# A change to a kernel

A Trainium2 kernel in raw Bass. Each change is traced through the code before it is run; then its result is given, and at the end why.

## The inputs

From the reference program:

~~~python
kernel_name = 'mk_cond_seq_d2_seqx_r4_1e7ce3'
~~~

The reference program's inputs, by name, type and shape:

~~~text
x: float32 [8, 256, 256]
cond_1024: float32 [8, 256]
mask_BxSxSx11_ik0: int32 [8, 256, 256, 11]
L0_cond_W_self: float32 [256, 512]
L0_cond_b_self: float32 [256]
L0_cond_w_bias: float32 [11]
L0_cond_b_bias: float32 []
L0_cond_Wq: float32 [2, 256, 256]
L0_cond_bq: float32 [2, 256]
L0_cond_Wk: float32 [2, 256, 256]
L0_cond_bk: float32 [2, 256]
L0_cond_Wout: float32 [2, 16, 16, 256]
L0_cond_bout: float32 [2, 256]
L1_cond_Wm: float32 [256, 1536]
L1_cond_bm: float32 [1536]
L1_cond_Lam_re: float32 [64]
L1_cond_Lam_im: float32 [64]
L1_cond_B_re: float32 [64, 256]
L1_cond_B_im: float32 [64, 256]
L1_cond_C_re: float32 [256, 64]
L1_cond_C_im: float32 [256, 64]
L1_cond_D_diag: float32 [256]
L1_cond_log_step: float32 [64]
L1_cond_Wc: float32 [256, 512]
L1_cond_bc: float32 [512]
L1_cond_W1: float32 [256, 1024]
L1_cond_b1: float32 [1024]
L1_cond_W2: float32 [1024, 256]
L1_cond_b2: float32 [256]
~~~

## The kernel

This version passes the check below. Parts that the changes do not touch are left out, as marked.

~~~python
from contextlib import ExitStack
import numpy as np
import concourse.bass as bass
from concourse import mybir
F32 = mybir.dt.float32
F32R = mybir.dt.float32r
I32 = mybir.dt.int32
ALU = mybir.AluOpType
ACT = mybir.ActivationFunctionType
AX_X = mybir.AxisListType.X
P = 128
B = 8
N = 256
F = 256
KT = F // P
NT = N // P
D = 2
H = 16
G = F // H
M = 20
L = 11
HM = H * M
HB = P // G
CH = 6
CR = CH * M
CHUNK_HEAD = (0, 6, 10)
CHUNK_COLS = ((0, 96), (96, 192), (192, 256))
NC = len(CHUNK_HEAD)
KV = B * M
GB = 4
GR = GB * M
S = 64
FF = 4 * F
FT = FF // P
NEG = -9000000000000000.0
EPS = 1e-5
ROUND = 12582912.0
TWO_PI = 6.283185307179586
# ... lines 39 to 44 left out
SIN_SCALE = 6.2831845
C_ID = 0
C_REP = C_ID + P
C_VMASK = C_REP + D * HM
C_KMASK = C_VMASK + F
C_BSEL = C_KMASK + HB
C_KVSEL = C_BSEL + B
C_GSEL = C_KVSEL + KV
C_TIME = C_GSEL + GB * CR
C_SIGN = C_TIME + N
C_ROW = C_SIGN + 1
C_ONE = C_ROW + P
C_BIASROW = C_ONE + P
C_END = C_BIASROW + 1
# ... lines 59 to 89 left out
def build(nc, dram):
    ctx = ExitStack()
    with ctx:
        def sb(name, shape, dt=F32):
            return ctx.enter_context(nc.sbuf_tensor(name, shape, dt))
        def sem(name):
            return ctx.enter_context(nc.semaphore(name))
        def f32(ap):
            return ap.bitcast(F32)
# ... lines 99 to 112 left out
        gl_h, gl_l = sb("gl_h", [P, FT, N], F32R), sb("gl_l", [P, FT, N], F32R)
# ... lines 114 to 116 left out
        w2_h, w2_l = sb("w2_h", [P, FT, F], F32R), sb("w2_l", [P, FT, F], F32R)
        NMOD = 8 * KT
        late = sb("late", [P, KT * NMOD * P])
        wmod = late[:, :].rearrange("p (k n) -> p k n", k=KT)
        gl = late[:, 0:FT * N].rearrange("p (k n) -> p k n", n=N)
        aT, cz, ffT, y2_even = (late[:, (FT + 2 * k) * N:(FT + 2 * k + 2) * N].rearrange("p (k n) -> p k n", n=N)
                                for k in range(4))
        condT = sb("condT", [P, KT, P])
        rows = sb("rows", [1, F + D * F])
        bq = sb("bq", [P, D * KT])
# ... lines 127 to 179 left out
        cur_g = sb("cur_g", [P, 4])
# ... lines 181 to 184 left out
        half, eps = sb("half", [P, NT]), sb("eps", [P, NT])
        mrs = sb("mrs", [P, 2, NT])
        ln = sb("ln", [P, 2, NT, F])
        y2 = y2_even, sb("y2_odd", [P, NT, F])
        uT = sb("uT", [P, KT, N])
        gdu = sb("gdu", [P, KT, N])
        bu = sb("bu", [P, 2, N])
# ... lines 192 to 195 left out
        res = sb("res", [P, NT, F])
        ps = ctx.enter_context(nc.psum_tensor("ps", [P, 8, 512], F32))
        ROWS, FEAT, SCORE, PROB, B6, B7 = 0, 1, 2, 4, 6, 7
        def bank(n, *dims):
            size = int(np.prod(dims))
            return ps[:, n, 0:size] if len(dims) == 1 else ps[:, n, 0:size].rearrange(
                "p (a b) -> p a b", a=dims[0])
# ... lines 203 to 232 left out
        scored, maxed, shifted_s, exped, summed, inverted, probs_ready = (sem(n) for n in (
            "scored", "maxed", "shifted_ready", "exped", "summed", "inverted", "probs_ready"))
# ... lines 235 to 240 left out
        u_ready, gdu_ready, bu_ready, bu_turned, zin_s, z_s, cz_s, c_ready, a_ready, at_ready = (sem(n) for n in (
            "u_ready", "gdu_ready", "bu_ready", "bu_turned", "scan_input", "scanned", "z_turned",
            "c_ready", "a_ready", "at_ready"))
        y2_ready, m_ready, m_hs, m_ls, h_ready, gelu_s, gl_hs, gl_ls = (sem(n) for n in (
            "y2_ready", "m_ready", "m_h_ready", "m_l_ready", "h_ready", "gelu_done", "gelu_h_ready",
            "gelu_l_ready"))
        ff_ready, ff_copied, fft_ready, res_ready = (sem(n) for n in (
            "ff_ready", "ff_copied", "fft_ready", "res_ready"))
        block = ctx.enter_context(nc.Block())
        GIVEN = 1
        def waited(eng, signal, value):
            if not (isinstance(value, int) and value <= 0):
                eng.wait_ge(signal, value)
        def stepper(eng, chain):
            count = {}
            def step(ins, signal=chain):
                count[signal.name] = count.get(signal.name, 0) + 1
                ins.then_inc(signal, 1)
                eng.wait_ge(signal, count[signal.name])
            return step
        def all_turns(eng, turn):
            turn(1, 0, None, 1)
            with eng.Fori(0, B - 3, 2) as i:
                turn(i + 2, i + 1, i, 0)
                turn(i + 3, i + 2, i + 1, 1)
            turn(None, B - 1, B - 2, 0)
            turn(None, None, B - 1, 1)
        @block.sync
        def _(sp):
            def load_xT(u):
                waited(sp, x_low, u)
                sp.dma_start(xT[:], dram["xT"][bass.ds(u, 1)].rearrange("b p k n -> (b p) k n")).then_inc(s_xT, 16)
            def load_adj(u):
                waited(sp, counted, u)
                waited(sp, label_floats, u)
                sp.dma_start(adj[:], dram["adj"][bass.ds(u, 1)].rearrange("b p t l -> (b p) t l")).then_inc(s_adj, 16)
            def load_x(u):
                waited(sp, y_ready, u)
                sp.dma_start(x[:], dram["x"][bass.ds(u, 1)].rearrange("b (t p) f -> p (b t) f", p=P)).then_inc(s_x, 16)
            def store(u):
                sp.wait_ge(res_ready, GIVEN + u + 1)
                sp.dma_start(dram["out"][bass.ds(u, 1)].rearrange("b (t p) f -> p (b t) f", p=P), res[:]).then_inc(s_out, 16)
            for signal, count in ((ff_copied, KT), (ff_ready, KT), (res_ready, 1), (s_out, 16)):
                sp.sem_inc(signal, GIVEN * count)
            for name in ("wself", "xkv", "wk"):
                sp.dma_start(parts[name][0][:], dram[name]).then_inc(loaded[name], 16)
            load_xT(0)
            sp.dma_start(const[:], dram["const"]).then_inc(s_const, 16)
            for name in ("wq", "wout"):
                sp.dma_start(parts[name][0][:], dram[name]).then_inc(loaded[name], 16)
            load_adj(0)
            load_x(0)
            sp.dma_start(wmod[:], dram["wmod"]).then_inc(s_wmod, 16)
            for name, before in (("w1", "wq"), ("w2", "wout")):
                sp.wait_ge(low, at[before])
                if name == "w2":
                    sp.wait_ge(cond_ready, 1)
                sp.dma_start(parts[name][0][:], dram[name]).then_inc(loaded[name], 16)
            for u in (1, 2):
                load_xT(u)
                load_adj(u)
                load_x(u)
            with sp.Fori(0, B - 3) as i:
                load_xT(i + 3)
                load_adj(i + 3)
                load_x(i + 3)
                store(i)
            for u in range(B - 3, B):
                store(u)
            sp.wait_ge(s_out, 16 * (GIVEN + B))
        @block.gpsimd
        def _(pool):
            step = stepper(pool, s5_step)
            def exp_steps(out, v, t):
# ... lines 315 to 326 left out
                step(pool.tensor_tensor(out, q, sci[:].bitcast(F32), ALU.mult))
            def x_parts(u):
                pool.wait_ge(x_high, u + 1)
                pool.tensor_tensor(x_l[:], xT[:], f32(x_h[:]), ALU.subtract).then_inc(x_low, 1)
            def label_weights(u):
                pool.wait_ge(label_floats, u + 1)
                pool.tensor_tensor(weighed[:], weighed[:], wbias[:].unsqueeze(1).broadcast_to([P, NT * D * M, L]),
                                   ALU.mult).then_inc(label_weighed, 1)
            def key_blocks(u):
                waited(pool, scored, NT * u)
                keys = kh[:, :, bass.ds(u * M, M)]
                pool.tensor_tensor(kbd[:], keys.unsqueeze(2).broadcast_to([P, D * KT, HB, M]),
                                   const[:, C_KMASK:C_KMASK + HB].unsqueeze(1).unsqueeze(3)
                                   .broadcast_to([P, D * KT, HB, M]), ALU.mult).then_inc(kbd_ready, 1)
            def value_blocks(u):
                waited(pool, attended, u)
                pool.tensor_copy(vbd[0:CR, :, :].rearrange("p d f -> p (d f)"),
                                 vo_all[0:CR, bass.ds(u, 1), :].rearrange("p b f -> p (b f)")).then_inc(vbd_ready, 1)
            def probabilities(u, t):
                pool.wait_ge(inverted, NT * u + t + 1)
                pool.tensor_tensor(soft[:, t], soft[:, t], srec[:, t].unsqueeze(2).broadcast_to([P, D * H, M]),
                                   ALU.mult).then_inc(probs_ready, 1)
            def rstd_of(u, k):
                pool.wait_ge(mv_s[k], NT * u + NT)
                pool.tensor_tensor(veps[:, k], mv[:, k, :, 1], eps[:], ALU.add).then_inc(veps_s[k], 1)
                pool.wait_ge(veps_s[k], u + 1)
                pool.tensor_tensor(rstd[:, k], veps[:, k], half[:], ALU.pow).then_inc(rstd_s[k], 1)
                pool.wait_ge(rstd_s[k], u + 1)
                pool.tensor_tensor(mrs[:, k], mv[:, k, :, 0], rstd[:, k], ALU.mult).then_inc(mrs_s[k], 1)
            def take_s5_params(u):
                waited(pool, a_ready, KT * u)
                pool.tensor_copy(cur_a[:], par_a[:, bass.ds(u, 1), :].rearrange("p b k -> p (b k)")).then_inc(cur_a_s, 1)
            def take_mlp_params(u):
                waited(pool, m_ready, KT * u)
                pool.tensor_copy(cur_f[:], par_f[:, bass.ds(u, 1), 0:4].rearrange("p b k -> p (b k)")).then_inc(cur_f_s, 1)
            def take_gate(u):
                pool.wait_ge(ff_copied, KT * (GIVEN + u))
                pool.tensor_copy(cur_g[:], par_f[:, bass.ds(u, 1), 4:8].rearrange("p b k -> p (b k)")).then_inc(cur_g_s, 1)
            def skip_term(u):
                pool.wait_ge(u_ready, KT * u + KT)
                pool.tensor_tensor(gdu[:], uT[:], cur_a[:, 6:6 + KT].unsqueeze(2).broadcast_to([P, KT, N]), ALU.mult)\
                    .then_inc(gdu_ready, 1)
            def mlp_low_part(name):
                whole, part_h, part_l = parts[name]
                pool.wait_ge(high, at[name])
                pool.tensor_tensor(part_l[:], whole[:], f32(part_h[:]), ALU.subtract).then_inc(low_mlp, 1)
            def turn(ua, ub, uc, odd):
                if ub is not None:
                    take_s5_params(ub)
                if ua is not None:
                    x_parts(ua)
                if ub is not None:
                    take_mlp_params(ub)
                if uc is not None:
                    take_gate(uc)
                if ua is not None:
                    key_blocks(ua)
                if ub is not None:
                    skip_term(ub)
                if ua is not None:
                    label_weights(ua)
                    value_blocks(ua)
                if uc is None:
                    mlp_low_part("w1")
                if ua is not None:
                    probabilities(ua, 0)
                    probabilities(ua, 1)
                if ub is not None:
                    rstd_of(ub, 1)
                if ua is not None:
                    rstd_of(ua, 0)
                if uc is None:
                    mlp_low_part("w2")
# ... lines 400 to 425 left out
            T = lambda k: tb[:, k, :]
# ... lines 427 to 475 left out
            probabilities(0, 0)
            probabilities(0, 1)
            rstd_of(0, 0)
            pool.wait_ge(params_step, 11)
            all_turns(pool, turn)
        @block.scalar
        def _(act):
            def tokens_high(u):
                act.wait_ge(s_xT, 16 * u + 16)
                waited(act, feat_ready, u)
                act.activation(x_h[:], xT[:], ACT.Copy).then_inc(x_high, 1)
            def label_float(u):
                act.wait_ge(s_adj, 16 * u + 16)
                waited(act, label_sums, u)
                act.activation(weighed[:], adj[:], ACT.Copy).then_inc(label_floats, 1)
            def features_high(u):
                act.wait_ge(feat_ready, u + 1)
                act.activation(sf_h[:], bank(FEAT, KT, N), ACT.Copy).then_inc(feat_h, 1)
            def queries(u, d):
                act.wait_ge(q_ready, D * u + d + 1)
                for k in range(KT):
                    act.activation(qT[:, d, k], bank(ROWS + d, KT, N)[:, k], ACT.Identity,
                                   bias=bq[:, d * KT + k:d * KT + k + 1]).then_inc(q_copied, 1)
            def additive(u):
                act.wait_ge(addt_ready, u + 1)
                act.activation(addT[:], bank(PROB + 1, NT, P), ACT.Copy).then_inc(addt_copied, 1)
            def exponentials(u, t):
                act.wait_ge(shifted_s, NT * u + t + 1)
                act.activation(soft[:, t], soft[:, t], ACT.Exp).then_inc(exped, 1)
            def transposed(u, t):
                act.wait_ge(pt_ready, NT * u + t + 1)
                act.activation(pT[0:CR, t], ps[0:CR, PROB:PROB + D, 0:NC * P], ACT.Copy).then_inc(pt_copied, 1)
            def s5_input(u):
                act.wait_ge(lnt_ready[0], u + 1)
                act.wait_ge(cur_a_s, u + 1)
                for k in range(KT):
                    act.activation(uT[:, k], bank(B6, KT, N)[:, k], ACT.Identity, bias=cur_a[:, 2 + k:3 + k],
                                   scale=cur_a[:, k:k + 1]).then_inc(u_ready, 1)
            def mlp_input(u):
                act.wait_ge(lnt_ready[1], u + 1)
                act.wait_ge(cur_f_s, u + 1)
                waited(act, m_ls, u)
                for k in range(KT):
                    act.activation(mt[:, k], bank(B6, KT, N)[:, k], ACT.Identity, bias=cur_f[:, 2 + k:3 + k],
                                   scale=cur_f[:, k:k + 1]).then_inc(m_ready, 1)
            def gelus(u, q):
                act.wait_ge(h_ready, FT // 2 * u + q + 1)
                if q == 0:
                    act.wait_ge(ff_ready, KT * (GIVEN + u))
                for k in (2 * q, 2 * q + 1):
                    act.activation(gl[:, k], bank((PROB, B7)[q % 2], 2, N)[:, k % 2], ACT.Gelu_apprx_tanh,
                                   bias=b12[:, k:k + 1]).then_inc(gelu_s, 1)
                act.wait_ge(gelu_s, FT * u + 2 * q + 2)
                act.activation(gl_h[:, 2 * q:2 * q + 2], gl[:, 2 * q:2 * q + 2], ACT.Copy).then_inc(gl_hs, 1)
            def mlp_output(u):
                act.wait_ge(cur_g_s, u + 1)
                for k in range(KT):
                    act.wait_ge(ff_ready, KT * (GIVEN + u) + k + 1)
                    act.activation(ffT[:, k], ps[:, (B7, ROWS)[k], 0:N], ACT.Identity, bias=cur_g[:, 2 + k:3 + k],
                                   scale=cur_g[:, k:k + 1]).then_inc(ff_copied, 1)
            def turn(ua, ub, uc, odd):
                if ua is not None:
                    tokens_high(ua)
                if uc is not None:
                    gelus(uc, 0)
                if ub is not None:
                    s5_input(ub)
                if uc is not None:
                    gelus(uc, 1)
                if ua is not None:
                    features_high(ua)
                    label_float(ua)
                    queries(ua, 0)
                    queries(ua, 1)
                if uc is not None:
                    gelus(uc, 2)
                else:
                    high_part("w1")
                if ua is not None:
                    additive(ua)
                if uc is not None:
                    gelus(uc, 3)
                if ua is not None:
                    exponentials(ua, 0)
                    exponentials(ua, 1)
                    transposed(ua, 0)
                if ub is not None:
                    mlp_input(ub)
                if ua is not None:
                    transposed(ua, 1)
                if uc is not None:
                    mlp_output(uc)
                else:
                    high_part("w2")
            def high_part(name):
                whole, part_h, _ = parts[name]
                act.wait_ge(loaded[name], 16)
                act.activation(part_h[:], whole[:], ACT.Copy).then_inc(high, 1)
            act.dma_start(wselfq[:], dram["wselfq"]).then_inc(s_wselfq, 16)
            act.wait_ge(cleared, 1)
# ... lines 576 to 599 left out
            for d in range(D):
                act.wait_ge(kh_ready, d + 1)
                for k in range(KT):
                    act.activation(kh[:, d * KT + k], bank(SCORE + 1 + d, KT, KV)[:, k], ACT.Identity,
                                   bias=bk[:, d * KT + k:d * KT + k + 1]).then_inc(kh_copied, 1)
            high_part("wout")
            features_high(0)
# ... lines 607 to 609 left out
            for g in range(B // GB):
                act.wait_ge(vo_ready, g + 1)
                act.activation(vo_h[0:GR, g], ps[0:GR, (PROB, SCORE)[g], :], ACT.Copy).then_inc(vo_hs, 1)
            additive(0)
            act.wait_ge(turns, 2)
# ... lines 615 to 618 left out
            act.wait_ge(bwt_ready, 1)
            act.activation(bwT[:].rearrange("p k s q -> p (k s q)"), ps[:, 7, :], ACT.Copy).then_inc(bwt_copied, 1)
            transposed(0, 0)
            transposed(0, 1)
            all_turns(act, turn)
        @block.tensor
        def _(pe):
            def three(out, wh, wl, xh, xl, first, last):
                pe.matmul(out, wh, xh, start=first, stop=False, skip_group_check=True)
                pe.matmul(out, wh, xl, start=False, stop=False, skip_group_check=True)
                return pe.matmul(out, wl, xh, start=False, stop=last, skip_group_check=True)
            def rowsums(u):
                pe.wait_ge(x_high, u + 1)
                pe.wait_ge(x_low, u + 1)
                waited(pe, q_copied, D * KT * u)
                for k in range(KT):
                    for part in (x_h, x_l):
                        last = pe.matmul(bank(ROWS, N), ones_r[:], part[:, k], start=k == 0 and part is x_h,
                                         stop=k == KT - 1 and part is x_l)
                last.then_inc(row_sums, 1)
            def features(u):
                waited(pe, y_ready, u)
                for f in range(KT):
                    out, cols = bank(FEAT, KT, N)[:, f], slice(f * P, (f + 1) * P)
# ... lines 643 to 648 left out
            def queries(u, d):
                if d == 0:
                    pe.wait_ge(feat_h, u + 1)
                    pe.wait_ge(feat_l, u + 1)
                for f in range(KT):
                    cols = slice(d * F + f * P, d * F + (f + 1) * P)
                    for k in range(KT):
                        last = three(bank(ROWS + d, KT, N)[:, f], wq_h[:, k, cols], wq_l[:, k, cols],
                                     sf_h[:, k], sf_l[:, k], k == 0, k == KT - 1)
                last.then_inc(q_ready, 1)
            def additive(u):
                pe.wait_ge(add_ready, 2 * u + 2)
                waited(pe, pt_copied, NT * u)
                for t in range(NT):
                    last = pe.transpose(bank(PROB + 1, NT, P)[:, t], addn[:, t].rearrange("p d m -> p (d m)"), ident)
                last.then_inc(addt_ready, 1)
            def scores(u, t):
                if t == 0:
                    pe.wait_ge(kbd_ready, u + 1)
                    pe.wait_ge(q_copied, D * KT * (u + 1))
                    pe.wait_ge(addt_copied, u + 1)
                waited(pe, shifted_s, NT * u + t)
                rows_t = slice(t * P, (t + 1) * P)
                for d in range(D):
                    out = ps[:, SCORE + d, 0:HM]
                    pe.matmul(out, addT[:, t], rep_r[:, d], start=True, stop=False, skip_group_check=True)
                    for k in range(KT):
                        last = pe.matmul(out[:, k * HB * M:(k + 1) * HB * M], qT[:, d, k, rows_t],
                                         kbd[:, d * KT + k].rearrange("p h m -> p (h m)"), start=False,
                                         stop=k == KT - 1, skip_group_check=True)
                last.then_inc(scored, 1)
            def prob_transposes(u, t):
                pe.wait_ge(probs_ready, NT * u + t + 1)
                waited(pe, pt_copied, NT * u + t)
                if t == 0:
                    waited(pe, gelu_s, FT * (u - 1) - 2)
                for d in range(D):
                    rows_of = soft[:, t, d * H:(d + 1) * H].rearrange("p h m -> p (h m)")
                    for c, h in enumerate(CHUNK_HEAD):
                        last = pe.transpose(ps[0:CR, PROB + d, c * P:(c + 1) * P],
                                            rows_of[:, h * M:h * M + CR], ident)
                last.then_inc(pt_ready, 1)
            def own_features(u):
                for t in range(NT):
                    rows_t = slice(t * P, (t + 1) * P)
                    for k in range(KT):
                        out = ps[:, FEAT, t * F + k * P:t * F + (k + 1) * P]
                        pe.matmul(out, sf_h[:, k, rows_t], ident_r[:], start=t == 0 and k == 0, stop=False,
                                  skip_group_check=True)
                        pe.matmul(out, sf_l[:, k, rows_t], ident_r[:], start=False, stop=False,
                                  skip_group_check=True)
            def attend(u, t):
                if t == 0:
                    pe.wait_ge(vbd_ready, u + 1)
                pe.wait_ge(pt_copied, NT * u + t + 1)
                for d in range(D):
                    for c, (lo, hi) in enumerate(CHUNK_COLS):
                        last = pe.matmul(ps[:, FEAT, t * F + lo:t * F + hi], pT[0:CR, t, d, c * P:(c + 1) * P],
                                         vbd[0:CR, d, lo:hi], start=False,
                                         stop=t == NT - 1 and d == D - 1 and c == NC - 1, skip_group_check=True)
                if t == NT - 1:
                    last.then_inc(attended, 1)
            def ln_transposes(u, n):
                pe.wait_ge(ln_s[n], NT * u + NT)
                if n == 0:
                    waited(pe, m_ready, KT * u)
                for t in range(NT):
                    for k in range(KT):
                        last = pe.transpose(bank(B6, KT, N)[:, k, t * P:(t + 1) * P],
                                            ln[:, n, t, k * P:(k + 1) * P], ident)
                last.then_inc(lnt_ready[n], 1)
            def s5_in(u):
                pe.wait_ge(u_ready, KT * u + KT)
                for s in range(2):
                    for k in range(KT):
                        last = pe.matmul(bank(B6, 2, N)[:, s], bwT[:, k, s], uT[:, k], start=k == 0,
                                         stop=k == KT - 1)
                last.then_inc(bu_ready, 1)
# ... lines 727 to 733 left out
            def s5_transposes(u):
                pe.wait_ge(a_ready, KT * (u + 1))
                for t in range(NT):
                    for k in range(KT):
                        last = pe.transpose(bank(B6, NT, F)[:, t, k * P:(k + 1) * P],
                                            aT[:, k, t * P:(t + 1) * P], ident)
                last.then_inc(at_ready, 1)
            def mlp_up(u, q):
                if q == 0:
                    pe.wait_ge(m_hs, u + 1)
                    pe.wait_ge(m_ls, u + 1)
                if q == 1:
                    pe.wait_ge(res_ready, GIVEN + u)
                if q >= 2:
                    pe.wait_ge(gelu_s, FT * u + 2 * q - 2)
                for j in range(2):
                    cols = slice((2 * q + j) * P, (2 * q + j + 1) * P)
                    for k in range(KT):
                        last = three(bank((PROB, B7)[q % 2], 2, N)[:, j], w1_h[:, k, cols],
                                     w1_l[:, k, cols], m_h[:, k], m_l[:, k], k == 0, k == KT - 1)
                last.then_inc(h_ready, 1)
            def mlp_down(u, q):
                if q == 0:
                    pe.wait_ge(gelu_s, FT * u + FT)
                pe.wait_ge(gl_hs, FT // 2 * u + q + 1)
                pe.wait_ge(gl_ls, FT // 2 * u + q + 1)
                for f in range(KT):
                    cols = slice(f * P, (f + 1) * P)
                    for k in (2 * q, 2 * q + 1):
                        last = three(ps[:, (B7, ROWS)[f], 0:N], w2_h[:, k, cols], w2_l[:, k, cols], gl_h[:, k],
                                     gl_l[:, k], k == 0, k == FT - 1)
                    if q == FT // 2 - 1:
                        last.then_inc(ff_ready, 1)
            def mlp_transposes(u):
                for k in range(KT):
                    pe.wait_ge(ff_copied, KT * (GIVEN + u) + k + 1)
                    for t in range(NT):
                        last = pe.transpose(bank(B7, NT, F)[:, t, k * P:(k + 1) * P],
                                            ffT[:, k, t * P:(t + 1) * P], ident)
                last.then_inc(fft_ready, 1)
            def turn(ua, ub, uc, odd):
                if uc is not None:
                    mlp_up(uc, 0)
                if ub is not None:
                    ln_transposes(ub, 0)
                if uc is not None:
                    mlp_up(uc, 1)
                if ua is not None:
                    rowsums(ua)
                    features(ua)
                if ub is not None:
                    s5_in(ub)
                if ua is not None:
                    queries(ua, 0)
                    queries(ua, 1)
                if uc is not None:
                    mlp_up(uc, 2)
                if ua is not None:
                    additive(ua)
                if uc is not None:
                    mlp_up(uc, 3)
                if ua is not None:
                    scores(ua, 0)
                if ub is not None:
                    s5_out(ub)
                if ua is not None:
                    scores(ua, 1)
                if ub is not None:
                    s5_transposes(ub)
                if ua is not None:
                    own_features(ua)
                if uc is not None:
                    mlp_down(uc, 0)
                if ua is not None:
                    prob_transposes(ua, 0)
                if uc is not None:
                    mlp_down(uc, 1)
                if ub is not None:
                    ln_transposes(ub, 1)
                if ua is not None:
                    prob_transposes(ua, 1)
                    attend(ua, 0)
                if uc is not None:
                    mlp_down(uc, 2)
                if ua is not None:
                    attend(ua, 1)
                if uc is not None:
                    mlp_down(uc, 3)
                    mlp_transposes(uc)
                else:
                    pe.wait_ge(high, at["w2"])
                    pe.wait_ge(low_mlp, 2)
# ... lines 826 to 888 left out
                    .then_inc(vo_spread, 1)
            pe.wait_ge(kh_copied, D * KT)
            scores(0, 0)
            own_features(0)
            scores(0, 1)
            pe.wait_ge(bw_ready, 2)
            pe.wait_ge(vo_masked, B)
            for k in range(KT):
# ... lines 897 to 915 left out
        def _(dve):
            def nonzero(u):
                dve.wait_ge(row_sums, u + 1)
                dve.tensor_scalar(nz[0:64], ps[0:64, ROWS, 0:N], 0.0, const[0:64, bass.ds(u + C_BSEL, 1)],
                                  ALU.not_equal, ALU.mult).then_inc(nz_ready, 1)
            def features_low(u):
                dve.wait_ge(feat_h, u + 1)
                dve.tensor_tensor(sf_l[:], bank(FEAT, KT, N), f32(sf_h[:]), ALU.subtract).then_inc(feat_l, 1)
            def label_counts(u):
                dve.wait_ge(s_adj, 16 * u + 16)
                dve.tensor_reduce(count[:], adj[:], AX_X, ALU.add).then_inc(counted, 1)
            def label_biases(u):
# ... lines 928 to 936 left out
                dve.wait_ge(label_add, 2 * u + 2)
                waited(dve, addt_ready, u)
                dve.tensor_copy(addn[:, :, :, 0:M].bitcast(F32R), addv[:]).then_inc(add_ready, 1)
                dve.wait_ge(add_ready, 2 * u + 1)
                dve.tensor_tensor(addn[:, :, :, M:2 * M].bitcast(F32R), addv[:], addn[:, :, :, 0:M],
                                  ALU.subtract).then_inc(add_ready, 1)
            def shift(u, t):
                dve.wait_ge(scored, NT * u + t + 1)
                s = ps[:, SCORE:SCORE + D, 0:HM].rearrange("p d (h m) -> p d h m", m=M)
                dve.tensor_reduce(smax[:, t].rearrange("p (d h) -> p d h", d=D), s, AX_X, ALU.max).then_inc(maxed, 1)
                dve.wait_ge(maxed, NT * u + t + 1)
                dve.tensor_tensor(soft[:, t].rearrange("p (d h) m -> p d h m", d=D), s,
                                  smax[:, t].rearrange("p (d h) -> p d h", d=D).unsqueeze(3)
                                  .broadcast_to([P, D, H, M]), ALU.subtract).then_inc(shifted_s, 1)
            def sums(u, t):
                dve.wait_ge(exped, NT * u + t + 1)
                dve.tensor_reduce(ssum[:, t], soft[:, t], AX_X, ALU.add).then_inc(summed, 1)
                dve.wait_ge(summed, NT * u + t + 1)
                dve.reciprocal(srec[:, t], ssum[:, t]).then_inc(inverted, 1)
            def residual(u):
                dve.wait_ge(attended, u + 1)
                dve.wait_ge(s_x, 16 * u + 16)
                dve.scalar_tensor_tensor(out=y[:], in0=bank(FEAT, NT, F), scalar=0.0, in1=x[:], op0=ALU.max,
                                         op1=ALU.add).then_inc(y_ready, 1)
            def statistics(u, n, odd=0):
                v = (y, y2[odd])[n]
                dve.wait_ge((y_ready, y2_ready)[n], u + 1)
                for t in range(NT):
                    dve.bn_stats(st[:, n, t], v[:, t]).then_inc(stats_s[n], 1)
            def aggregate(u, n, op):
                dve.wait_ge(stats_s[n], NT * u + NT)
                op()
                for t in range(NT):
                    dve.bn_aggr(mv[:, n, t], st[:, n, t]).then_inc(mv_s[n], 1)
            def normalize(u, n, odd=0):
                v = (y, y2[odd])[n]
                dve.wait_ge(mrs_s[n], u + 1)
                for t in range(NT):
                    dve.tensor_scalar(ln[:, n, t], v[:, t], rstd[:, n, t:t + 1], mrs[:, n, t:t + 1],
                                      ALU.mult, ALU.subtract).then_inc(ln_s[n], 1)
            def scan(u):
                dve.wait_ge(bu_ready, u + 1)
                dve.tensor_tensor(bu[:], bank(B6, 2, N), rot[:], ALU.mult).then_inc(bu_turned, 1)
                dve.wait_ge(bu_turned, u + 1)
                dve.tensor_tensor(zin[:], bu[:, 0], bu[:, 1], ALU.add).then_inc(zin_s, 1)
# ... lines 982 to 990 left out
                for k in range(KT):
                    dve.scalar_tensor_tensor(out=aT[:, k], in0=bank(B6, KT, N)[:, k], scalar=cur_a[:, 4 + k:5 + k],
                                             in1=gdu[:, k], op0=ALU.mult, op1=ALU.add).then_inc(a_ready, 1)
            def s5_residual(u, odd):
                dve.wait_ge(at_ready, u + 1)
                dve.tensor_tensor(y2[odd][:], bank(B6, NT, F), y[:], ALU.add).then_inc(y2_ready, 1)
            def mlp_high(u):
                dve.wait_ge(m_ready, KT * u + KT)
                waited(dve, h_ready, FT // 2 * u)
                dve.tensor_copy(m_h[:], mt[:]).then_inc(m_hs, 1)
            def mlp_low(u):
                dve.wait_ge(m_hs, u + 1)
                dve.tensor_tensor(m_l[:], mt[:], f32(m_h[:]), ALU.subtract).then_inc(m_ls, 1)
            def gelu_low(u, q):
                dve.wait_ge(gl_hs, FT // 2 * u + q + 1)
                two = slice(2 * q, 2 * q + 2)
                dve.tensor_tensor(gl_l[:, two], gl[:, two], f32(gl_h[:, two]), ALU.subtract).then_inc(gl_ls, 1)
            def result(u, odd):
                dve.wait_ge(fft_ready, u + 1)
                dve.wait_ge(s_out, 16 * (GIVEN + u))
                dve.tensor_tensor(res[:], bank(B7, NT, F), y2[odd][:], ALU.add).then_inc(res_ready, 1)
            def turn(ua, ub, uc, odd):
                if ua is not None:
                    label_counts(ua)
                    nonzero(ua)
                if uc is not None:
                    gelu_low(uc, 0)
                if ua is not None:
                    features_low(ua)
                if uc is not None:
                    gelu_low(uc, 1)
                if ub is not None:
                    scan(ub)
                if ua is not None:
                    label_biases(ua)
                if uc is not None:
                    gelu_low(uc, 2)
                    gelu_low(uc, 3)
                if ua is not None:
                    shift(ua, 0)
                if ub is not None:
                    gated(ub)
                if ua is not None:
                    shift(ua, 1)
                    sums(ua, 0)
                if ub is not None:
                    s5_residual(ub, 1 - odd)
                    statistics(ub, 1, 1 - odd)
                    aggregate(ub, 1, lambda: None if ua is None else sums(ua, 1))
                    normalize(ub, 1, 1 - odd)
                    mlp_high(ub)
                if ua is not None:
                    residual(ua)
                    statistics(ua, 0)
                    aggregate(ua, 0, lambda: mlp_low(ub))
                    normalize(ua, 0)
                elif ub is not None:
                    mlp_low(ub)
                if uc is not None:
                    result(uc, odd)
            def low_part(name):
                whole, part_h, part_l = parts[name]
                dve.wait_ge(high, at[name])
                dve.tensor_tensor(part_l[:], whole[:], f32(part_h[:]), ALU.subtract).then_inc(low, 1)
# ... lines 1055 to 1059 left out
            dve.tensor_copy(ident_r[:], ident).then_inc(consts_r, 1)
            dve.tensor_copy(rep_r[:].rearrange("p d k -> p (d k)"), const[:, C_REP:C_REP + D * HM]).then_inc(consts_r, 1)
            dve.tensor_copy(gsel_r[:].rearrange("p b k -> p (b k)"), const[:, C_GSEL:C_GSEL + GB * CR])\
                .then_inc(consts_r, 1)
            dve.wait_ge(cond_ready, 1)
            dve.tensor_copy(qw[:], bank(B6, F)).then_inc(qw_ready, 1)
            dve.wait_ge(qw_ready, 1)
            for r in (32, 96):
# ... lines 1068 to 1123 left out
            step(dve.tensor_tensor(pf[1], pt[:, 2], shift_f, ALU.add))
            step(dve.tensor_copy(pf[2], gate_f))
            step(dve.tensor_tensor(pf[3], gate_f, per_feature(FT), ALU.mult))
            all_turns(dve, turn)
def kernel(x, cond_1024, mask_BxSxSx11_ik0, L0_cond_W_self, L0_cond_b_self, L0_cond_w_bias, L0_cond_b_bias,
           L0_cond_Wq, L0_cond_bq, L0_cond_Wk, L0_cond_bk, L0_cond_Wout, L0_cond_bout, L1_cond_Wm, L1_cond_bm,
           L1_cond_Lam_re, L1_cond_Lam_im, L1_cond_B_re, L1_cond_B_im, L1_cond_C_re, L1_cond_C_im,
# ... lines 1131 to 1172 left out
    dram = {n[3:]: nc.dram_tensor(n, a.shape, mybir.dt.from_np(a.dtype), kind="ExternalInput").ap()
            for n, a in arrays.items()}
    dram["out"] = nc.dram_tensor("out", (B, N, F), F32, kind="ExternalOutput").ap()
# ... lines 1176 to 1178 left out
~~~

## The check

Each version is built for the chip and then run in the instruction-level simulator with its race detector on. The run must end, and the outputs must be finite and agree with the reference within bounds. A version can fail by a data race, a semaphore race, a deadlock, NaN or inf, wrong values, a read of memory that it has not written, or a refusal by the build. The simulator fills memory that was never written with NaN and refuses most reads of bytes that still belong to an earlier tile.

## Change 1, to the kernel above

~~~diff
--- before.py
+++ after.py
@@ -119,8 +119,8 @@
         late = sb("late", [P, KT * NMOD * P])
         wmod = late[:, :].rearrange("p (k n) -> p k n", k=KT)
         gl = late[:, 0:FT * N].rearrange("p (k n) -> p k n", n=N)
-        aT, cz, ffT, y2_even = (late[:, (FT + 2 * k) * N:(FT + 2 * k + 2) * N].rearrange("p (k n) -> p k n", n=N)
-                                for k in range(4))
+        aT, cz, ffT, y2 = (late[:, (FT + 2 * k) * N:(FT + 2 * k + 2) * N].rearrange("p (k n) -> p k n", n=N)
+                           for k in range(4))
         condT = sb("condT", [P, KT, P])
         rows = sb("rows", [1, F + D * F])
         bq = sb("bq", [P, D * KT])
@@ -185,7 +185,7 @@
         half, eps = sb("half", [P, NT]), sb("eps", [P, NT])
         mrs = sb("mrs", [P, 2, NT])
         ln = sb("ln", [P, 2, NT, F])
-        y2 = y2_even, sb("y2_odd", [P, NT, F])
+        y2_kept = sb("y2_kept", [P, NT, F])
         uT = sb("uT", [P, KT, N])
         gdu = sb("gdu", [P, KT, N])
         bu = sb("bu", [P, 2, N])
@@ -241,8 +241,8 @@
         u_ready, gdu_ready, bu_ready, bu_turned, zin_s, z_s, cz_s, c_ready, a_ready, at_ready = (sem(n) for n in (
             "u_ready", "gdu_ready", "bu_ready", "bu_turned", "scan_input", "scanned", "z_turned",
             "c_ready", "a_ready", "at_ready"))
-        y2_ready, m_ready, m_hs, m_ls, h_ready, gelu_s, gl_hs, gl_ls = (sem(n) for n in (
-            "y2_ready", "m_ready", "m_h_ready", "m_l_ready", "h_ready", "gelu_done", "gelu_h_ready",
+        y2_ready, y2_copied, m_ready, m_hs, m_ls, h_ready, gelu_s, gl_hs, gl_ls = (sem(n) for n in (
+            "y2_ready", "y2_copied", "m_ready", "m_h_ready", "m_l_ready", "h_ready", "gelu_done", "gelu_h_ready",
             "gelu_l_ready"))
         ff_ready, ff_copied, fft_ready, res_ready = (sem(n) for n in (
             "ff_ready", "ff_copied", "fft_ready", "res_ready"))
@@ -259,12 +259,12 @@
                 eng.wait_ge(signal, count[signal.name])
             return step
         def all_turns(eng, turn):
-            turn(1, 0, None, 1)
-            with eng.Fori(0, B - 3, 2) as i:
-                turn(i + 2, i + 1, i, 0)
-                turn(i + 3, i + 2, i + 1, 1)
-            turn(None, B - 1, B - 2, 0)
-            turn(None, None, B - 1, 1)
+            turn(2, 1, 0, None)
+            with eng.Fori(0, B - 3) as i:
+                turn(i + 3, i + 2, i + 1, i)
+            turn(None, B - 1, B - 2, B - 3)
+            turn(None, None, B - 1, B - 2)
+            turn(None, None, None, B - 1)
         @block.sync
         def _(sp):
             def load_xT(u):
@@ -296,16 +296,19 @@
                 if name == "w2":
                     sp.wait_ge(cond_ready, 1)
                 sp.dma_start(parts[name][0][:], dram[name]).then_inc(loaded[name], 16)
+            load_xT(1)
+            load_adj(1)
             for u in (1, 2):
-                load_xT(u)
-                load_adj(u)
+                load_xT(u + 1)
+                load_adj(u + 1)
                 load_x(u)
-            with sp.Fori(0, B - 3) as i:
-                load_xT(i + 3)
-                load_adj(i + 3)
+            with sp.Fori(0, B - 4) as i:
+                load_xT(i + 4)
+                load_adj(i + 4)
                 load_x(i + 3)
                 store(i)
-            for u in range(B - 3, B):
+            load_x(B - 1)
+            for u in range(B - 4, B):
                 store(u)
             sp.wait_ge(s_out, 16 * (GIVEN + B))
         @block.gpsimd
@@ -370,26 +373,26 @@
                 whole, part_h, part_l = parts[name]
                 pool.wait_ge(high, at[name])
                 pool.tensor_tensor(part_l[:], whole[:], f32(part_h[:]), ALU.subtract).then_inc(low_mlp, 1)
-            def turn(ua, ub, uc, odd):
+            def turn(un, ua, ub, uc):
                 if ub is not None:
                     take_s5_params(ub)
-                if ua is not None:
-                    x_parts(ua)
-                if ub is not None:
                     take_mlp_params(ub)
                 if uc is not None:
                     take_gate(uc)
                 if ua is not None:
+                    label_weights(ua)
                     key_blocks(ua)
                 if ub is not None:
                     skip_term(ub)
                 if ua is not None:
-                    label_weights(ua)
                     value_blocks(ua)
                 if uc is None:
                     mlp_low_part("w1")
                 if ua is not None:
                     probabilities(ua, 0)
+                if un is not None:
+                    x_parts(un)
+                if ua is not None:
                     probabilities(ua, 1)
                 if ub is not None:
                     rstd_of(ub, 1)
@@ -476,6 +479,7 @@
             probabilities(0, 0)
             probabilities(0, 1)
             rstd_of(0, 0)
+            x_parts(1)
             pool.wait_ge(params_step, 11)
             all_turns(pool, turn)
         @block.scalar
@@ -531,20 +535,23 @@
                 act.wait_ge(cur_g_s, u + 1)
                 for k in range(KT):
                     act.wait_ge(ff_ready, KT * (GIVEN + u) + k + 1)
-                    act.activation(ffT[:, k], ps[:, (B7, ROWS)[k], 0:N], ACT.Identity, bias=cur_g[:, 2 + k:3 + k],
+                    act.activation(ffT[:, k], ps[:, (B7, SCORE)[k], 0:N], ACT.Identity, bias=cur_g[:, 2 + k:3 + k],
                                    scale=cur_g[:, k:k + 1]).then_inc(ff_copied, 1)
-            def turn(ua, ub, uc, odd):
-                if ua is not None:
-                    tokens_high(ua)
+            def keep_y2(u):
+                act.wait_ge(y2_ready, u + 1)
+                act.wait_ge(res_ready, GIVEN + u)
+                act.activation(y2_kept[:], y2[:], ACT.Copy).then_inc(y2_copied, 1)
+            def turn(un, ua, ub, uc):
                 if uc is not None:
                     gelus(uc, 0)
+                if ua is not None:
+                    features_high(ua)
                 if ub is not None:
                     s5_input(ub)
                 if uc is not None:
                     gelus(uc, 1)
-                if ua is not None:
-                    features_high(ua)
-                    label_float(ua)
+                    keep_y2(uc)
+                if ua is not None:
                     queries(ua, 0)
                     queries(ua, 1)
                 if uc is not None:
@@ -557,12 +564,15 @@
                     gelus(uc, 3)
                 if ua is not None:
                     exponentials(ua, 0)
+                if un is not None:
+                    label_float(un)
+                    tokens_high(un)
+                if ua is not None:
                     exponentials(ua, 1)
                     transposed(ua, 0)
+                    transposed(ua, 1)
                 if ub is not None:
                     mlp_input(ub)
-                if ua is not None:
-                    transposed(ua, 1)
                 if uc is not None:
                     mlp_output(uc)
                 else:
@@ -620,6 +630,8 @@
             act.activation(bwT[:].rearrange("p k s q -> p (k s q)"), ps[:, 7, :], ACT.Copy).then_inc(bwt_copied, 1)
             transposed(0, 0)
             transposed(0, 1)
+            tokens_high(1)
+            label_float(1)
             all_turns(act, turn)
         @block.tensor
         def _(pe):
@@ -667,10 +679,9 @@
                     pe.wait_ge(kbd_ready, u + 1)
                     pe.wait_ge(q_copied, D * KT * (u + 1))
                     pe.wait_ge(addt_copied, u + 1)
-                waited(pe, shifted_s, NT * u + t)
                 rows_t = slice(t * P, (t + 1) * P)
                 for d in range(D):
-                    out = ps[:, SCORE + d, 0:HM]
+                    out = ps[:, (SCORE, ROWS)[t] + d, 0:HM]
                     pe.matmul(out, addT[:, t], rep_r[:, d], start=True, stop=False, skip_group_check=True)
                     for k in range(KT):
                         last = pe.matmul(out[:, k * HB * M:(k + 1) * HB * M], qT[:, d, k, rows_t],
@@ -689,6 +700,7 @@
                                             rows_of[:, h * M:h * M + CR], ident)
                 last.then_inc(pt_ready, 1)
             def own_features(u):
+                pe.wait_ge(shifted_s, NT * u + NT)
                 for t in range(NT):
                     rows_t = slice(t * P, (t + 1) * P)
                     for k in range(KT):
@@ -752,15 +764,17 @@
                         last = three(bank((PROB, B7)[q % 2], 2, N)[:, j], w1_h[:, k, cols],
                                      w1_l[:, k, cols], m_h[:, k], m_l[:, k], k == 0, k == KT - 1)
                 last.then_inc(h_ready, 1)
-            def mlp_down(u, q):
+            def mlp_down(u, q, ua):
                 if q == 0:
                     pe.wait_ge(gelu_s, FT * u + FT)
+                    if ua is not None:
+                        pe.wait_ge(shifted_s, NT * ua + 1)
                 pe.wait_ge(gl_hs, FT // 2 * u + q + 1)
                 pe.wait_ge(gl_ls, FT // 2 * u + q + 1)
                 for f in range(KT):
                     cols = slice(f * P, (f + 1) * P)
                     for k in (2 * q, 2 * q + 1):
-                        last = three(ps[:, (B7, ROWS)[f], 0:N], w2_h[:, k, cols], w2_l[:, k, cols], gl_h[:, k],
+                        last = three(ps[:, (B7, SCORE)[f], 0:N], w2_h[:, k, cols], w2_l[:, k, cols], gl_h[:, k],
                                      gl_l[:, k], k == 0, k == FT - 1)
                     if q == FT // 2 - 1:
                         last.then_inc(ff_ready, 1)
@@ -771,17 +785,17 @@
                         last = pe.transpose(bank(B7, NT, F)[:, t, k * P:(k + 1) * P],
                                             ffT[:, k, t * P:(t + 1) * P], ident)
                 last.then_inc(fft_ready, 1)
-            def turn(ua, ub, uc, odd):
+            def turn(un, ua, ub, uc):
                 if uc is not None:
                     mlp_up(uc, 0)
-                if ub is not None:
-                    ln_transposes(ub, 0)
-                if uc is not None:
-                    mlp_up(uc, 1)
                 if ua is not None:
                     rowsums(ua)
                     features(ua)
                 if ub is not None:
+                    ln_transposes(ub, 0)
+                if uc is not None:
+                    mlp_up(uc, 1)
+                if ub is not None:
                     s5_in(ub)
                 if ua is not None:
                     queries(ua, 0)
@@ -800,25 +814,22 @@
                     scores(ua, 1)
                 if ub is not None:
                     s5_transposes(ub)
+                if uc is not None:
+                    mlp_down(uc, 0, ua)
+                    mlp_down(uc, 1, ua)
                 if ua is not None:
                     own_features(ua)
-                if uc is not None:
-                    mlp_down(uc, 0)
-                if ua is not None:
                     prob_transposes(ua, 0)
                 if uc is not None:
-                    mlp_down(uc, 1)
-                if ub is not None:
-                    ln_transposes(ub, 1)
+                    mlp_down(uc, 2, ua)
                 if ua is not None:
                     prob_transposes(ua, 1)
                     attend(ua, 0)
-                if uc is not None:
-                    mlp_down(uc, 2)
-                if ua is not None:
                     attend(ua, 1)
-                if uc is not None:
-                    mlp_down(uc, 3)
+                if ub is not None:
+                    ln_transposes(ub, 1)
+                if uc is not None:
+                    mlp_down(uc, 3, ua)
                     mlp_transposes(uc)
                 else:
                     pe.wait_ge(high, at["w2"])
@@ -942,7 +953,8 @@
                                   ALU.subtract).then_inc(add_ready, 1)
             def shift(u, t):
                 dve.wait_ge(scored, NT * u + t + 1)
-                s = ps[:, SCORE:SCORE + D, 0:HM].rearrange("p d (h m) -> p d h m", m=M)
+                first = (SCORE, ROWS)[t]
+                s = ps[:, first:first + D, 0:HM].rearrange("p d (h m) -> p d h m", m=M)
                 dve.tensor_reduce(smax[:, t].rearrange("p (d h) -> p d h", d=D), s, AX_X, ALU.max).then_inc(maxed, 1)
                 dve.wait_ge(maxed, NT * u + t + 1)
                 dve.tensor_tensor(soft[:, t].rearrange("p (d h) m -> p d h m", d=D), s,
@@ -958,8 +970,8 @@
                 dve.wait_ge(s_x, 16 * u + 16)
                 dve.scalar_tensor_tensor(out=y[:], in0=bank(FEAT, NT, F), scalar=0.0, in1=x[:], op0=ALU.max,
                                          op1=ALU.add).then_inc(y_ready, 1)
-            def statistics(u, n, odd=0):
-                v = (y, y2[odd])[n]
+            def statistics(u, n):
+                v = (y, y2)[n]
                 dve.wait_ge((y_ready, y2_ready)[n], u + 1)
                 for t in range(NT):
                     dve.bn_stats(st[:, n, t], v[:, t]).then_inc(stats_s[n], 1)
@@ -968,8 +980,8 @@
                 op()
                 for t in range(NT):
                     dve.bn_aggr(mv[:, n, t], st[:, n, t]).then_inc(mv_s[n], 1)
-            def normalize(u, n, odd=0):
-                v = (y, y2[odd])[n]
+            def normalize(u, n):
+                v = (y, y2)[n]
                 dve.wait_ge(mrs_s[n], u + 1)
                 for t in range(NT):
                     dve.tensor_scalar(ln[:, n, t], v[:, t], rstd[:, n, t:t + 1], mrs[:, n, t:t + 1],
@@ -991,9 +1003,10 @@
                 for k in range(KT):
                     dve.scalar_tensor_tensor(out=aT[:, k], in0=bank(B6, KT, N)[:, k], scalar=cur_a[:, 4 + k:5 + k],
                                              in1=gdu[:, k], op0=ALU.mult, op1=ALU.add).then_inc(a_ready, 1)
-            def s5_residual(u, odd):
+            def s5_residual(u):
                 dve.wait_ge(at_ready, u + 1)
-                dve.tensor_tensor(y2[odd][:], bank(B6, NT, F), y[:], ALU.add).then_inc(y2_ready, 1)
+                waited(dve, y2_copied, u)
+                dve.tensor_tensor(y2[:], bank(B6, NT, F), y[:], ALU.add).then_inc(y2_ready, 1)
             def mlp_high(u):
                 dve.wait_ge(m_ready, KT * u + KT)
                 waited(dve, h_ready, FT // 2 * u)
@@ -1005,13 +1018,12 @@
                 dve.wait_ge(gl_hs, FT // 2 * u + q + 1)
                 two = slice(2 * q, 2 * q + 2)
                 dve.tensor_tensor(gl_l[:, two], gl[:, two], f32(gl_h[:, two]), ALU.subtract).then_inc(gl_ls, 1)
-            def result(u, odd):
+            def result(u):
                 dve.wait_ge(fft_ready, u + 1)
                 dve.wait_ge(s_out, 16 * (GIVEN + u))
-                dve.tensor_tensor(res[:], bank(B7, NT, F), y2[odd][:], ALU.add).then_inc(res_ready, 1)
-            def turn(ua, ub, uc, odd):
-                if ua is not None:
-                    label_counts(ua)
+                dve.tensor_tensor(res[:], bank(B7, NT, F), y2_kept[:], ALU.add).then_inc(res_ready, 1)
+            def turn(un, ua, ub, uc):
+                if ua is not None:
                     nonzero(ua)
                 if uc is not None:
                     gelu_low(uc, 0)
@@ -1034,20 +1046,19 @@
                     shift(ua, 1)
                     sums(ua, 0)
                 if ub is not None:
-                    s5_residual(ub, 1 - odd)
-                    statistics(ub, 1, 1 - odd)
+                    s5_residual(ub)
+                    statistics(ub, 1)
                     aggregate(ub, 1, lambda: None if ua is None else sums(ua, 1))
-                    normalize(ub, 1, 1 - odd)
+                    normalize(ub, 1)
                     mlp_high(ub)
+                    mlp_low(ub)
                 if ua is not None:
                     residual(ua)
                     statistics(ua, 0)
-                    aggregate(ua, 0, lambda: mlp_low(ub))
+                    aggregate(ua, 0, lambda: None if un is None else label_counts(un))
                     normalize(ua, 0)
-                elif ub is not None:
-                    mlp_low(ub)
-                if uc is not None:
-                    result(uc, odd)
+                if uc is not None:
+                    result(uc)
             def low_part(name):
                 whole, part_h, part_l = parts[name]
                 dve.wait_ge(high, at[name])
@@ -1124,6 +1135,7 @@
             step(dve.tensor_tensor(pf[1], pt[:, 2], shift_f, ALU.add))
             step(dve.tensor_copy(pf[2], gate_f))
             step(dve.tensor_tensor(pf[3], gate_f, per_feature(FT), ALU.mult))
+            label_counts(1)
             all_turns(dve, turn)
 def kernel(x, cond_1024, mask_BxSxSx11_ik0, L0_cond_W_self, L0_cond_b_self, L0_cond_w_bias, L0_cond_b_bias,
            L0_cond_Wq, L0_cond_bq, L0_cond_Wk, L0_cond_bk, L0_cond_Wout, L0_cond_bout, L1_cond_Wm, L1_cond_bm,
~~~

### Trace

1. Hunks in order, without judgement.
 - `y2_even` becomes a single `y2` in `late`; `y2_odd` becomes `y2_kept`, same size.
 - Semaphore `y2_copied` is added.
 - `all_turns` passes (un, ua, ub, uc), with one turn per loop trip.
 - SP: xT and adj are loaded one unit further ahead; the loop is `Fori(0, B - 4)`.
 - Pool: `x_parts(un)` moves late in the turn, `label_weights` moves early, and `x_parts(1)` joins the prologue.
 - ScalarE: the second `ffT` source bank goes from ROWS (0) to SCORE (2); `keep_y2` is added; `tokens_high` and `label_float` take un; `tokens_high(1)` and `label_float(1)` join the prologue.
 - TensorE: `scores` drops its `shifted_s` wait and uses banks 2,3 for t=0 and 0,1 for t=1; `own_features` gains a `shifted_s` wait; `mlp_down` uses bank 2 and gains a wait; the turn is reordered.
 - VectorE: `shift` reads the matching banks; `s5_residual` waits `y2_copied`; `result` reads `y2_kept`; `label_counts(un)` moves; `label_counts(1)` joins the prologue.

2. `all_turns`, B = 8. First turn is (2,1,0,None). The loop runs i = 0..4: i=0 gives (3,2,1,0), i=2 gives (5,4,3,2), i=4 gives (7,6,5,4). The tail is (None,7,6,5), (None,None,7,6), (None,None,None,7). ua covers 1..7, ub 0..7, uc 0..7, un 2..7. Unit 0 in role ua and unit 1 in role un belong to the prologue, which gained `x_parts(1)`, `tokens_high(1)`, `label_float(1)` and `label_counts(1)`. Unit coverage is complete. In the last turn ub is None, and `aggregate(ua, 0, ...)` sits inside `if ua is not None`, so no None reaches `aggregate`.

3. SP loads. xT and adj: 0, then 1, then 2 and 3 from `load_xT(u + 1)`, then i = 0..3 gives 4..7. x: 0, 1, 2, then 3..6, then `load_x(B - 1)` = 7. Stores: 0..3 in the loop, `range(4, 8)` after. Every unit appears once. `load_xT(1)` waits `x_low` 1, which Pool raises after `x_high` 1, so both readers of xT are finished. `load_adj(1)` waits `counted` and `label_floats`, the two readers of `adj`. No overwrite is seen there.

4. Y2 copy. `keep_y2(u)` waits `y2_ready` u+1 and `res_ready` GIVEN + u; the second is raised by `result(u-1)`, the last reader of `y2_kept`. `s5_residual(u)` waits `y2_copied` u, so the copy of unit u-1 is complete before y2 is overwritten. Does `result(u)` see the copy without its own wait? It waits `fft_ready` u+1, which follows `ff_copied` KT·(GIVEN+u)+KT, raised by ScalarE after `keep_y2` on its strict FIFO queue. The order is chained. The copy is SBUF to SBUF on ScalarE, which is legal. Can `keep_y2(uc)` wait on something of its own turn? Unit uc was ub one turn before, so `y2_ready` uc+1 was raised earlier. No cycle appears here.

5. Score banks. For t=1 `(SCORE, ROWS)[t] + d` gives banks 0 and 1. Bank 0 held queries d=0 and bank 1 held queries d=1, and before that the features. `scores(u,0)` waits `q_copied` D·KT·(u+1), so the query reads are done. The features readers finished before `queries`, which waits `feat_h` and `feat_l`. Bank 1 is also FEAT, the accumulator that `own_features` opens with `start=t == 0 and k == 0`. So scores for t=1 must be written and shifted before `own_features` runs; that is the purpose of the new `pe.wait_ge(shifted_s, NT * u + NT)`.

6. Question: does every caller of `own_features` issue `scores(u,1)` before it? In `turn` the order is `scores(ua, 0)`, `s5_out`, `scores(ua, 1)`, `s5_transposes`, `mlp_down(uc, 0, ua)`, `mlp_down(uc, 1, ua)`, `own_features(ua)`. There both scores precede it, and `shift(ua, 1)` can raise `shifted_s` to 2·ua + 2. The turn is consistent.

7. The other caller is the TensorE prologue, which is printed:
 `pe.wait_ge(kh_copied, D * KT)`
 `scores(0, 0)`
 `own_features(0)`
 `scores(0, 1)`
 The diff has TensorE hunks up to the one at old line 800, and the next is at old line 942 in VectorE. No hunk touches these lines, near old 890. The order in the prologue is therefore unchanged.

8. Running it with u = 0. `scores(0,0)` ends with `last.then_inc(scored, 1)`: scored = 1. VectorE's `shift(0,0)` waits scored ≥ 1, then increments `shifted_s` to 1. TensorE then meets `own_features(0)`: `pe.wait_ge(shifted_s, 2)`. The second increment comes from `shift(0,1)`, which begins with `dve.wait_ge(scored, NT * u + t + 1)` = scored ≥ 2. That increment of `scored` comes from `scores(0,1)`, which TensorE issues only after `own_features(0)`. TensorE waits for VectorE, and VectorE waits for TensorE.

9. Could another increment free it? The printed increment of `shifted_s` is in `shift`, and that of `scored` is in `scores`. The SP seeds name only `ff_copied`, `ff_ready`, `res_ready` and `s_out`. An extra seed on `shifted_s` would also have let the former `waited(pe, shifted_s, NT * u + t)` and `exponentials`' wait pass early, so the counts used in printed code fit a semaphore that starts at 0. The VectorE prologue lines are left out, but `shift(0,1)` cannot raise `shifted_s` without its own wait on `scored`. The TensorE queue's reordering, as the Trainium skill's page on TensorE states, only pulls LDWEIGHTS ahead; matmuls start and complete in program order. It offers no way past a semaphore wait standing before `own_features`.

10. Even without that wait, the prologue order would be bad: `scores(0,1)` with `start=True` into bank 1 would overwrite the `own_features(0)` partial sums, since bank 1 is FEAT. The PSUM page of the Trainium skill says a starting matmul clears the bits of the whole bank and overwrites. That would be a later wrong value; the wait stops the run first.

11. Remaining places. `mlp_down` puts f=1 in bank 2 and waits `shifted_s` NT·ua + 1, so the t=0 scores have been read. The next writer of bank 2, `scores(ua+1, 0)`, follows `mlp_transposes`' `ff_copied` wait on the same queue, so ScalarE's read is done. The later `rowsums` write in bank 0 follows this turn's `own_features`, which waits on the shift of t=1. `features_low`, `label_biases` and `gated` keep their places. Parts of `scan`, `features`, `s5_out` and `label_biases` are left out and are not guessed at.

12. Could something fail before the prologue hang? Up to that point the changed work is only the DMA loads of unit 1 for xT and adj, whose waits were checked in step 3. ScalarE's `tokens_high(1)` comes after `transposed(0, 1)`, which needs the stuck TensorE, so it is not reached. The new tiles and operands raise no legality question. The first fault expected is a certain hang on every schedule: TensorE at `own_features(0)` waiting for `shifted_s` ≥ 2, VectorE at `shift(0,1)` waiting for `scored` ≥ 2. The forecast is a deadlock.

Verdict before the run: it deadlocks (chance of passing: 3 in 100).

### Result

The version deadlocked.

~~~text
DeadlockException: Deadlock detected!
simulate(): machine quiescent with 60 timeline(s) still parked — deadlock:
  core 0 I-1034: parked on SemWait { wait: SyncWait { sync_type: semaphore, id: 170, ant_name: Some("shifted_ready"), wait_mode: sem_ge_imm, wait_value: Some(2), wait_reg: None }, receive_overhead_ns: 29 }
  core 0 I-2145: parked on SemWait { wait: SyncWait { sync_type: semaphore, id: 168, ant_name: Some("scored"), wait_mode: sem_ge_imm, wait_value: Some(2), wait_reg: None }, receive_overhead_ns: 7 }
~~~

## Trying a fix

Steps 7 and 8 found it. I-1034 waits for `shifted_ready` 2, the wait in `own_features(0)`; I-2145 waits for `scored` 2, the wait in `shift(0, 1)`. The change added the first wait without moving the prologue's `scores(0, 1)` ahead of `own_features(0)`.

~~~diff
--- before.py
+++ after.py
@@ -901,6 +901,6 @@
             pe.wait_ge(kh_copied, D * KT)
             scores(0, 0)
+            scores(0, 1)
             own_features(0)
-            scores(0, 1)
             pe.wait_ge(bw_ready, 2)
             pe.wait_ge(vo_masked, B)
~~~

Both `scored` increments now precede the wait, so `shift(0, 1)` can raise `shifted_s` to 2, and bank 1 is read before `own_features(0)` opens its accumulation there. No count or space changes. The remaining risk is a second fault behind the deadlock, in left-out prologue lines that may use banks 0 or 1, or in the reordered turns. The printed turn waits trace without a cycle, so a pass is likely. Chance of passing: 82 in 100.

The patched version passed the check.

The run confirms that the swap ends the deadlock and that no second fault stood behind it in this check; the patched version was not run on a chip. The patch cures the fault: it adds no wait and keeps the change's banks. `turn`, the other printed caller, already has this order.

## Why change 1 failed

A wait cannot be satisfied if its count depends, directly or through other engines, on an increment that the same engine issues behind it; the rule comes from the code. Before the change the prologue order was safe, because `own_features` held no such wait and both tiles' scores stayed in banks 2 and 3. The new wait itself is needed, since the t=1 scores now use FEAT. A chip would hang too (not run).

The trace in hindsight. The forecast of a deadlock was right, and steps 7 and 8 decided it. Step 9 leaned on left-out VectorE prologue lines; the message settles that nothing else raised either semaphore in time. The message names no engine, and `exponentials(0, 1)` would wait for the same count of `shifted_ready`; that I-1034 is the wait in `own_features(0)` is inferred, while the passing swap bears out the cycle itself. The second fault of step 10, the t=1 scores overwriting bank 1 after `own_features(0)`, was not reached in the failing run; the patched version does not have it, because the same swap removes it.

To carry over. When a helper gains a wait on a later count, check every call site, prologue included, for whether all that its own engine must issue for that count to be raised, directly or through other engines, is issued before the wait. When its buffers move to other banks, check at each call site what else uses those banks.
